# A change to a kernel

A Trainium2 kernel in raw Bass. Each change is traced through the code before it is run; then its result is given, and at the end why.

## The inputs

From the reference program:

~~~python
kernel_name = 'mk_early_fusion_d1_tok_img768_r4_7f7ecd'
~~~

The reference program's inputs, by name, type and shape:

~~~text
x: float32 [16, 3, 224, 224]
txt: float32 [16, 512, 192]
L0_tok_W: float32 [192, 768]
L0_tok_b: float32 [192]
L0_attn_W_in: float32 [192, 902]
L0_attn_conv_w: float32 [512, 4]
L0_attn_conv_b: float32 [512]
L0_attn_dt_bias: float32 [6]
L0_attn_A_log: float32 [6]
L0_attn_D: float32 [6]
L0_attn_norm_w: float32 [384]
L0_attn_W_out: float32 [384, 192]
L0_ffn_Ws: float32 [192, 9]
L0_ffn_bs: float32 [9]
L0_ffn_W1: float32 [9, 192, 768]
L0_ffn_b1: float32 [9, 768]
L0_ffn_W2: float32 [9, 768, 192]
L0_ffn_b2: float32 [9, 192]
~~~

## The kernel

This version passes the check below. Parts that the changes do not touch are left out, as marked.

~~~python
import numpy as np
from contextlib import ExitStack
import concourse.bass as bass
from concourse import mybir
TIMES = 16
N_PATCH = 196
N_TEXT = 512
POSITIONS = N_PATCH + N_TEXT
D = 192
DK0 = 128
DK1 = D - DK0
P = 128
POS_TILE = P // TIMES
GT = 3
GROUPS = -(-POSITIONS // (POS_TILE * GT))
TILES = GROUPS * GT
TOKENS = POSITIONS * TIMES
TEXT_TILES = N_TEXT // POS_TILE
ROWS = TILES * P
# ... lines 20 to 24 left out
EXPERTS = 9
D_FF = 768
FCH = D_FF // P
SLOT = 2 * P
# ... lines 29 to 35 stand in the diff
PK = 2 * D
E_ROWS = DK1 + 2
HOT = 10
SLOTS_AT_ONCE = 6
SLOTS_AHEAD = 4
UNITS = 3
class Group:
    def __init__(self, j, r, cycle=2, text=False):
        self.j, self.r, self.cycle, self.text = j, r, cycle, text
        self.par = r % 2
    @property
    def n(self):
        return self.j * self.cycle + self.r
    def shift(self, d):
        q = self.r + d
        return Group(self.j + q // self.cycle, q % self.cycle, self.cycle, self.text)
def at_least(eng, sem, value):
    if isinstance(value, int) and value <= 0:
        return
    eng.wait_ge(sem, value)
def settle(eng, always):
    eng.sem_inc(always, 1)
class Chain:
    def __init__(self, eng, sem, n, per):
        self.eng, self.sem, self.n, self.per, self.k = eng, sem, n, per, 0
# ... lines 61 to 65 left out
    def link(self, ins):
        self.step(ins)
        self.sync()
    def done(self):
        assert self.k == self.per, (self.k, self.per)
def build_kernel(nc, x, txt, tok_W, tok_b, W_in, conv_w, conv_b, dt_bias, A_log, D_skip, norm_w, W_out,
                 Ws, bs, W1, b1, W2, b2, out):
    f32, bf16, f16, i32 = mybir.dt.float32, mybir.dt.bfloat16, mybir.dt.float16, mybir.dt.int32
    ALU, ACT, AX = mybir.AluOpType, mybir.ActivationFunctionType, mybir.AxisListType
    h_rows = nc.dram_tensor("h_rows", (ROWS, D), f32).ap()
    ffn_rows = nc.dram_tensor("ffn_rows", (ROWS, ROW_W), f32).ap()
# ... lines 77 to 80 left out
    with ctx:
# ... lines 82 to 85 left out
        def sems(name, n):
            return [sem(f"{name}{i}") for i in range(n)]
# ... lines 88 to 100 left out
        ident_h = sb("ident_h", [P, P], f16)
        magnitude, magnitude_all, bits, scale, inverse = [sb(n, [P, 4]) for n in
# ... lines 103 to 123 left out
        W1A, W1B, W1D, W1E = [w_h[:, i * E1W:(i + 1) * E1W].rearrange("p (e f) -> p e f", e=EXPERTS) for i in range(4)]
        W2hi, W2lo = [w_h[:, 4 * E1W + i * E2W:4 * E1W + (i + 1) * E2W].rearrange("p (e c d) -> p e c d", e=EXPERTS, c=FCH)
# ... lines 126 to 132 left out
        RB = 2 * 3 * 14
        ET = N_PATCH // 2
# ... lines 135 to 138 left out
        zeros = w_all[:, o + 4 * D:o + 6 * D]
# ... lines 140 to 149 left out
        arena = sb("arena", [P, ARENA])
# ... lines 151 to 154 left out
        class Area:
            def __init__(self, at=0):
                self.at = at
            def take(self, size, parts=P):
                a = arena[0:parts, self.at:self.at + size]
                self.at += size
                assert self.at <= ARENA, self.at
                return a
# ... lines 163 to 175 left out
        rows = [k3(r, ROW_W) for r in rows_flat]
        rows_h = [k3(r.bitcast(f16), 2 * ROW_W) for r in rows_flat]
        n32 = k3(ar.take(GT * D), D)
# ... lines 179 to 194 left out
        neg1, shift1, neg2, shift2 = [ar.take(GT) for _ in range(4)]
        st2 = ar.take(GT * 6)
        mv2 = ar.take(GT * 2)
        var2 = ar.take(GT)
        rs2 = ar.take(GT)
        ssq = ar.take(GT)
        ms = ar.take(GT)
        rsy = ar.take(GT)
        SH = GT * HEADS
        dtv, nabs, u_, den, rec, s_, w_, ser, relu, dts = [ar.take(SH) for _ in range(10)]
        A_causal = ar.take(HEADS * TIMES)
        lmax, rsum, rrec = [ar.take(GT) for _ in range(3)]
        ld_, le_, cand = [ar.take(GT * EXPERTS) for _ in range(3)]
        co = Area()
# ... lines 209 to 226 stand in the diff
        no_add = rt.take(OWN * TILES)
        to_slot = rt.take(OWN * TILES).rearrange("p (e k) -> p e k", e=OWN)
        iota_q = rt.take(P // 2).bitcast(bf16)
        iota_i16 = rt.take((SLOT_TILES + 1) // 2).bitcast(bf16)[:, 0:SLOT_TILES]
        iota_i = rt.take(SLOT_TILES)
        row_p1 = rt.take(1)
        seg0, count, before, total_e, tiles_e, tile_end, slot0 = [rt.take(OWN) for _ in range(7)]
        slot, is_pad, is_common = [rt.take(TILES) for _ in range(3)]
        slot_q, slot_i = [rt.take(TILES // 2).bitcast(bf16) for _ in range(2)]
        SL = SLOT_TILES
        at_q = [rt.take(HOT * P // 2).bitcast(bf16).rearrange("p (k q) -> p k q", q=P) for _ in range(2)]
        at_i = [rt.take(HOT * SL).bitcast(bf16).rearrange("p (k t i) -> p k t i", t=2, i=SL) for _ in range(2)]
        sums, = [rt.take(2 * SL)]
        row_f, empty, time_f, past = rt.take(SL), rt.take(SL), rt.take(SL), rt.take(SLOTS * OWN).rearrange("p (i e) -> p i e", e=OWN)
        expert_f = rt.take(SLOTS)
        ints = [rt.take(TILES).bitcast(i32) for _ in range(3)]
# ... lines 243 to 248 stand in the diff
        ld_w = sem("ld_w")
        ld_pw = sem("ld_pw")
# ... lines 251 to 263 left out
        ld_pix = sems("ld_pix", 2)
        pad_zeroed = sem("pad_zeroed")
# ... lines 266 to 280 left out
        ld_res = sems("ld_res", 2)
# ... lines 282 to 311 left out
        h2_done = sem("h2_done")
# ... lines 313 to 324 left out
        st_rows = sems("st_rows", 2)
        st_cols = sems("st_cols", 2)
        c_ready = sem("c_ready")
        e_ready = sem("e_ready")
        ld_cols = sems("ld_cols", 2)
        ld_rows = sems("ld_rows", 2)
        c1_mm = sem("c1_mm")
        c_gelu = sem("c_gelu")
        c_hi_done = sem("c_hi_done")
        c_lo_done = sem("c_lo_done")
        c2_mm = sem("c2_mm")
        c_w_done = sem("c_w_done")
        c_bias = sem("c_bias")
        base_done = sem("base_done")
        st_base = sems("st_base", 2)
        st_out = sems("st_out", 2)
# ... lines 341 to 344 left out
        hot_p = sem("hot_p")
        hot_mm = sem("hot_mm")
# ... lines 347 to 352 stand in the diff
        fx_mm = sem("fx_mm")
        fx_ev = sem("fx_ev")
        hid_mm = sem("hid_mm")
        gelu_done = sem("gelu_done")
        hi_done = sem("hi_done")
        lo_done = sem("lo_done")
        two_mm = sem("two_mm")
        mix_done = sem("mix_done")
# ... lines 361 to 382 left out
        O_BANK, O_COL = (1, 1, 0), (0, D, 0)
# ... lines 384 to 387 left out
        def valid(group, total=GROUPS):
            n = group.n
            return not isinstance(n, int) or 0 <= n < total
# ... lines 391 to 397 stand in the diff
            with eng.Fori(loop0 // cycle, loop1 // cycle) as j:
                for r in range(cycle):
                    step(Group(j, r, cycle))
            for n in range(loop1, last):
                step(Group(n // cycle, n % cycle, cycle))
        def patch_pipeline(eng, step, besides=None):
# ... lines 404 to 409 left out
            return n // 2 - 2 if isinstance(n, int) and 4 <= n < SPLIT_END and n % 2 == 0 else None
        def low_of(group):
# ... lines 412 to 423 stand in the diff
            return 2 if isinstance(group.n, int) and group.n == GROUPS - 1 else GT
        def loop_ended(eng):
            for r in range(2):
                eng.wait_ge(st_rows[r], 16 * (GROUPS // 2))
                eng.wait_ge(st_cols[r], 16 * (GROUPS // 2))
            eng.wait_ge(lg_mm, GROUPS)
# ... lines 430 to 439 stand in the diff
            g = G_m[:, k, :].rearrange("p (n j) -> p n j", j=TIMES).unsqueeze(1).to_broadcast([P, HEADS, POS_TILE, TIMES])
            d = decay.rearrange("p (k h j) -> p k h j", k=GT, h=HEADS)[:, k].unsqueeze(2).to_broadcast([P, HEADS, POS_TILE, TIMES])
            return eng.tensor_tensor(M_all[:, k].rearrange("p h (n j) -> p h n j", j=TIMES), g, d, ALU.mult)
        @block.sync
        def _(sp):
# ... lines 445 to 447 left out
            def load_pix(group):
                for u in range(2):
                    row0 = group.n * RB
                    if not isinstance(row0, int):
                        row0 = sp.snap(row0)
                    at_least(sp, pix_cut, group.n * 2 + u - 1)
                    sp.dma_start(pix[u], x_blocks[bass.ds(row0, RB), u * HALF:(u + 1) * HALF]).then_inc(ld_pix[u], 16)
            def load_stage(e):
                one = lambda ap: ap[bass.ds(e, 1)].rearrange("a p f -> p (a f)") if len(ap.shape) == 3 else ap[bass.ds(e, 1)]
                sp.dma_start(stage[:, 0:D_FF], one(W1[:, 0:DK0, :])).then_inc(ld_stage, 16)
                for i in range(2):
                    sp.dma_start(stage[i * DK1:(i + 1) * DK1, D_FF:2 * D_FF], one(W1[:, DK0:D, :])).then_inc(ld_stage, 16)
                sp.dma_start(stage[:, 2 * D_FF:STAGE].rearrange("p (a c d) -> p a c d", a=1, d=D),
                             W2.rearrange("e (c p) d -> p e c d", p=P)[:, bass.ds(e, 1)]).then_inc(ld_stage, 16)
            load_pix(Group(0, 1))
            def patch_step(s):
# ... lines 464 to 466 left out
                if valid(prv, 8):
                    for b in range(2):
# ... lines 469 to 472 left out
                        sp.dma_start(emb_rows[:, bass.ds(entry, 1)], hp[b].unsqueeze(1)).then_inc(st_emb[b], 16)
# ... lines 474 to 476 left out
            def load_tokens(dst, group, done):
                text = isinstance(group.n, int) and group.n * GT < TEXT_TILES or not isinstance(group.n, int) and group.text
                for k in range(GT):
                    tile = group.n * GT + k
                    if text and (not isinstance(tile, int) or tile < TEXT_TILES):
                        n0 = tile * POS_TILE
                        if not isinstance(n0, int):
                            n0 = sp.snap(n0)
                        sp.dma_start(dst[:, k, :], txt[:, bass.ds(n0, POS_TILE), :].rearrange("b n d -> n b d")).then_inc(done, 16)
                    else:
                        row0 = tile * P
                        if not isinstance(row0, int):
                            row0 = sp.snap(row0)
                        sp.dma_start(dst[:, k, :], h_rows[bass.ds(row0, P), :]).then_inc(done, 16)
            def load_h(group):
                at_least(sp, x32_done, group.n - 1)
# ... lines 493 to 505 stand in the diff
                    row0 = sp.snap(row0)
                at_least(sp, t3_ev, 3 * (group.n + 1))
                sp.dma_start(n_cols[bass.ds(row0, P), :], n_turned).then_inc(st_cols[group.par], 16)
            def step(group):
                if valid(group.shift(-3)):
# ... lines 511 to 540 left out
            sp.wait_ge(pad_zeroed, 32)
            sp.wait_ge(st_emb[0], 16 * 8)
            sp.wait_ge(st_emb[1], 16 * 8)
            def load_cols(group):
                row0 = group.n * P
                if not isinstance(row0, int):
                    row0 = sp.snap(row0)
                at_least(sp, c1_mm, 3 * (group.n - 1))
                sp.dma_start(c_cols[group.par].rearrange("p a t -> p (a t)"), n_cols[bass.ds(row0, P), :]).then_inc(ld_cols[group.par], 16)
                sp.dma_start(c_E[group.par][0:DK1, :], n_cols[bass.ds(row0, DK1), 2 * GT * P:3 * GT * P]).then_inc(ld_cols[group.par], 16)
            def row_block(group):
                row0 = group.n * (GT * P)
                if not isinstance(row0, int):
                    row0 = sp.snap(row0)
                n = tiles_of(group)
                return ffn_rows[bass.ds(row0, n * P), :].rearrange("(k p) d -> p k d", p=P), c_rows[group.par][:, 0:n]
            def load_c_rows(group):
# ... lines 558 to 568 stand in the diff
                    n0 = tile * POS_TILE + (N_PATCH if tile < TEXT_TILES else -N_TEXT)
                    n = POS_TILE if tile < TEXT_TILES else min(POS_TILE, N_PATCH - n0)
                    sp.dma_start(out[:, n0:n0 + n, :].rearrange("b n d -> n b d"),
                                 c_rows[group.par][0:n * TIMES, k, 0:D]).then_inc(st_out[group.par], 16)
            def common_step(group):
                nxt, prv = group.shift(1), group.shift(-1)
                if group.n < 0:
                    load_cols(nxt)
                    load_cols(group.shift(2))
                if valid(prv):
                    store_base(prv)
                    store_out(prv)
                if group.n >= 0 and valid(group.shift(2)):
                    load_cols(group.shift(2))
                if valid(nxt):
                    load_c_rows(nxt)
            for n in range(SPLIT_END, GROUPS):
                step(Group(n // 2, n % 2))
            for r in range(2):
                sp.wait_ge(st_rows[r], 16 * 2)
# ... lines 589 to 600 left out
            for n in range(SLOTS):
# ... lines 602 to 604 left out
                sp.dma_start(b2_row[t.r], b2_rows[bass.ds(e, 1), :].to_broadcast([P, D])).then_inc(f_bias[t.r], 16)
            for k in range(2):
                for r in range(2):
                    sp.wait_ge(f_out[k][r], 16 * ((SLOTS - r + 1) // 2))
        @block.gpsimd
        def _(pool):
            pool.memset(zeros, 0.0).then_inc(prep_g, 1)
# ... lines 612 to 617 left out
            pool.memset(minus_half[:, :], -0.5).then_inc(prep_g, 1)
            pool.wait_ge(prep_g, 6)
# ... lines 620 to 626 stand in the diff
                               pattern=[[-1, P]], channel_multiplier=1).then_inc(prep_g, 1)
            pool.affine_select(out=causal[:, :], in_=causal[:, :], compare_op=ALU.is_ge, fill=0.0, base=0,
                               pattern=[[1, P]], channel_multiplier=-1).then_inc(prep_g, 1)
            pool.wait_ge(prep_g, 9)
            pool.affine_select(out=later[:, :], in_=later[:, :], compare_op=ALU.is_ge, fill=0.0, base=TIMES - 1,
# ... lines 632 to 638 left out
            for dst, rows_ in ((Wa, W_in[0:DK0, :]), (Wb[0:DK1], W_in[DK0:D, :]), (Wb[DK1:P], W_in[DK0:D, :])):
                pool.dma_start(dst[:, 0:768], rows_[:, 0:768]).then_inc(ld_w, 16)
                pool.dma_start(dst[:, PROJ:IN_W], rows_[:, 768:896]).then_inc(ld_w, 16)
                pool.dma_start(dst[:, 768:PROJ], rows_[:, 896:902]).then_inc(ld_w, 16)
# ... lines 643 to 657 left out
            def power(src, dst, sem_, group, scale, ready, count, times=1.0):
# ... lines 659 to 661 left out
                neg, shift, mean = {id(rs1): (neg1, shift1, mv1), id(rs2): (neg2, shift2, mv2), id(rsy): (None, None, None)}[id(dst)]
# ... lines 663 to 674 left out
            def step(group):
                nxt, prv, pp, p3, after = group.shift(1), group.shift(-1), group.shift(-2), group.shift(-3), group.shift(2)
# ... lines 677 to 711 left out
            pool.iota(iota_q, [[1, P]], base=0, channel_multiplier=0, allow_small_or_imprecise_dtypes=True).then_inc(rt_g, 1)
            pool.iota(iota_i, [[1, SL]], base=0, channel_multiplier=0, allow_small_or_imprecise_dtypes=True).then_inc(rt_g, 1)
            pool.iota(iota_i16, [[1, SL]], base=0, channel_multiplier=0, allow_small_or_imprecise_dtypes=True).then_inc(rt_g, 1)
            pool.iota(row_p1, [[1, 1]], base=1, channel_multiplier=1, allow_small_or_imprecise_dtypes=True).then_inc(rt_g, 1)
# ... lines 716 to 719 left out
            for j in range(TILES // HOT):
                hot, k0 = at_i[j % 2], j * HOT
                pool.wait_ge(hot_i, j + 1)
                pool.tensor_tensor(hot[:, :, 0, :], hot[:, :, 1, :], iota_i16[:, k0:k0 + HOT].unsqueeze(2).to_broadcast([P, HOT, SL]), ALU.mult).then_inc(hot_k, 1)
# ... lines 724 to 733 stand in the diff
                    i = 2 * t.n + k
# ... lines 735 to 740 stand in the diff
                    pool.wait_ge(mix_done, i + 1)
                    pool.indirect_dma_start(out_rows, bass.IndirectOffsetOnAxis(ap=out_ids[:, i:i + 1], axis=0),
                                            mixed[t.par][k], None,
                                            bounds_check=TOKENS - 1, oob_is_err=False).then_inc(f_out[k][t.par], 16)
            def slot_step(t):
                if slot_valid(t.shift(SLOTS_AHEAD)):
                    gather(t.shift(SLOTS_AHEAD))
                if slot_valid(t.shift(-1)):
                    scatter(t.shift(-1))
            slot_pipeline(slot_step)
        @block.scalar
        def _(act):
# ... lines 753 to 758 left out
            def bias_rows():
                act.wait_ge(bias_v, 2)
                for r in range(2):
                    act.dma_start(WiE[DK1 + r:DK1 + r + 1, :], in_bias_h[:, r, :]).then_inc(ld_bias, 16)
# ... lines 763 to 772 left out
            def step(group):
                nxt, prv, pp, p3 = group.shift(1), group.shift(-1), group.shift(-2), group.shift(-3)
# ... lines 775 to 804 left out
                def move_split(AC, DD, E, sem_):
                    act.activation(AC, ps[:, 0, 0:384].bitcast(f16).rearrange("p (a k t) -> p a k t", a=2, k=GT), ACT.Copy).then_inc(sem_, 1)
                    src = ps[:, 1, 0:192].bitcast(f16).rearrange("p (k t) -> p k t", k=GT)
                    act.activation(DD, src, ACT.Copy).then_inc(sem_, 1)
                    act.activation(E[0:DK1], src[0:DK1], ACT.Copy).then_inc(sem_, 1)
# ... lines 810 to 814 left out
                tanh(1)
                if valid(p3):
# ... lines 817 to 823 stand in the diff
                if valid(nxt):
                    at_least(act, ln1_p, 4 * (nxt.n + 1))
# ... lines 826 to 833 left out
                if valid(group):
# ... lines 835 to 839 left out
                    act.activation(u_, nabs, ACT.Exp, scale=-1.0).then_inc(u_done, 1)
# ... lines 841 to 863 left out
                if valid(p3):
                    at_least(act, lg_read, p3.n + 1)
                    act.activation(le_, ld_, ACT.Exp, scale=inv_logit[:, 0:1]).then_inc(sm_exp, 1)
# ... lines 867 to 869 left out
                if e is not None:
                    act.activation(W2hi[:, e].rearrange("p c d -> p (c d)"), stage[:, 2 * D_FF:STAGE], ACT.Identity, scale=scale[:, 3:4]).then_inc(cv_hi, 1)
            pipeline(act, step, loop0=SPLIT_END, last=FIRST_LAST)
            def common_step(group):
                if valid(group):
                    w = tiles_of(group) * P
                    for i in range(GT):
                        b = c_pair(group, i)
                        if isinstance(group.n, int) and group.n == 0 and i == 0:
                            act.wait_ge(y2_done, GT * GROUPS)
                            act.wait_ge(G_mm, GROUPS)
                        at_least(act, c1_mm, GT * group.n + i + 1)
                        at_least(act, c_lo_done, GT * group.n + i - 1)
                        act.activation(c_g32[b][:, :, 0:w], ps[:, C_BANK[b]:C_BANK[b] + 2, 0:w], ACT.Gelu, scale=inv_h[:, 0:1]).then_inc(c_gelu, 1)
                        at_least(act, c_gelu, GT * group.n + i + 1)
# ... lines 885 to 890 stand in the diff
                        u = UNITS * t.n + i
                        act.wait_ge(hid_mm, u + 1)
                        at_least(act, lo_done, u - UNITS + 1)
                        act.activation(g32[i], ps[:, hid_bank(t, i), :], ACT.Gelu, scale=inv_h[:, 0:1]).then_inc(gelu_done, 1)
                        act.wait_ge(gelu_done, u + 1)
                        at_least(act, two_mm, 2 * (t.n - 1))
                        act.activation(g_hi[t.par][:, 2 * i:2 * i + 2, :], g32[i].rearrange("p (c t) -> p c t", c=2), ACT.Identity,
                                       scale=g_scale[:, 0:1]).then_inc(hi_done, 1)
            slot_pipeline(slot_step)
        @block.vector
        def _(dve):
# ... lines 902 to 912 left out
                dve.tensor_copy(*pix_move(group, u, 2, *WP_BANKS[2])).then_inc(pix_ev_v, 1)
            ch = Chain(dve, prep_v, 0, 0)
# ... lines 915 to 920 stand in the diff
            dve.wait_ge(prep_pe, 1)
            for n, bank in enumerate((0, 7, 4)):
# ... lines 923 to 970 left out
            def round_up(src_a, src_b, bias, bias_hl, by, out_):
                A, B, DD, E = out_
                sc.step(dve.tensor_scalar(A[:, :], src_a, by, None, ALU.mult))
                sc.step(dve.tensor_scalar(DD[:, :], src_b, by, None, ALU.mult))
            def rest_a(src_a, src_b, bias, bias_hl, by, out_):
                A, B, DD, E = out_
                sc.link(dve.tensor_scalar(bias_hl[0], bias, by[0:1], None, ALU.mult))
                sc.step(dve.scalar_tensor_tensor(B[:, :], src_a, by, A[:, :], ALU.mult, ALU.subtract))
            def rest_b(src_a, src_b, bias, bias_hl, by, out_):
                A, B, DD, E = out_
# ... lines 981 to 1010 left out
            def statistics(ch, st, mv, src):
                for k in range(GT):
                    ch.step(dve.bn_stats(st[:, 6 * k:6 * k + 6], src[:, k]))
                ch.sync()
                settle(dve, settled_v)
                for k in range(GT):
                    ch.step(dve.bn_aggr(mv[:, 2 * k:2 * k + 2], st[:, 6 * k:6 * k + 6]))
                ch.done()
# ... lines 1019 to 1064 left out
            def step(group):
                nxt, prv, pp, p3 = group.shift(1), group.shift(-1), group.shift(-2), group.shift(-3)
# ... lines 1067 to 1118 left out
                if ln_on:
# ... lines 1120 to 1122 left out
                    statistics(c1, st1, mv1, h_in[after.par])
                if valid(pp):
                    at_least(dve, rsy_c, 2 * (pp.n + 1))
# ... lines 1126 to 1140 stand in the diff
                if dt_on:
                    at_least(dve, u_done, group.n + 1)
                    cd.step(dve.tensor_scalar(den, u_, 2.0, None, ALU.add))
# ... lines 1144 to 1278 left out
            def name_rows():
                dve.wait_ge(hot_mm, TILES // HOT)
                rc.link(dve.tensor_copy(sums, ps[:, HOT_BANK, 0:2 * SL]))
                rc.link(dve.tensor_scalar(empty, sums[:, SL:2 * SL], 0.5, float(ROWS), ALU.is_lt, ALU.mult))
# ... lines 1283 to 1288 stand in the diff
                rc.link(dve.tensor_copy(row_f, row_tmp))
            def name_places():
                rc.step(dve.tensor_scalar(empty, row_f, N_TEXT - 0.5, -float(POSITIONS), ALU.is_gt, ALU.mult))
                rc.link(dve.tensor_scalar(sums[:, 0:SL], row_f, POSITIONS - 0.5, float(POSITIONS), ALU.is_gt, ALU.mult))
                rc.link(dve.scalar_tensor_tensor(empty, empty, float(N_PATCH), sums[:, 0:SL], ALU.add, ALU.add))
                rc.link(dve.tensor_tensor(row_f, row_f, empty, ALU.add))
                rc.link(dve.scalar_tensor_tensor(row_f, time_f, float(POSITIONS), row_f, ALU.mult, ALU.add))
                dve.tensor_copy(out_ids, row_f).then_inc(rt_done, 1)
# ... lines 1297 to 1321 left out
            def common_step(group):
                prv = group.shift(-1)
                def low_half(i):
                    if not valid(group):
                        return
                    b, w = c_pair(group, i), tiles_of(group) * P
                    at_least(dve, c_hi_done, GT * group.n + i + 1)
                    at_least(dve, c2_mm, GT * (group.n - 1))
                    dve.scalar_tensor_tensor(c_lo[group.par][:, 2 * i:2 * i + 2, 0:w], c_g32[b][:, :, 0:w], g_scale[:, 0:1],
                                             c_hi[group.par][:, 2 * i:2 * i + 2, 0:w], ALU.mult, ALU.subtract).then_inc(c_lo_done, 1)
                def add_common(k):
                    if not valid(prv) or k >= tiles_of(prv):
                        return
                    at_least(dve, c2_mm, GT * prv.n + k + 1)
                    at_least(dve, c_bias, GT * prv.n + k + 1)
                    dve.scalar_tensor_tensor(c_rows[prv.par][:, k, 0:D], ps[:, C_OUT[c_pair(prv, k)], 0:D], c_w[prv.par][:, k:k + 1],
                                             c_rows[prv.par][:, k, 0:D], ALU.mult, ALU.add).then_inc(base_done, 1)
                def add_bias():
                    if not valid(prv):
                        return
                    at_least(dve, c_w_done, 2 * (prv.n + 1))
                    for k in range(tiles_of(prv)):
                        dve.scalar_tensor_tensor(c_rows[prv.par][:, k, 0:D], b2_common[:, :], c_w[prv.par][:, k:k + 1],
                                                 c_rows[prv.par][:, k, 0:D], ALU.mult, ALU.add).then_inc(c_bias, 1)
                if valid(prv):
                    n = tiles_of(prv)
                    at_least(dve, ld_rows[prv.par], 16 * (prv.j + 1))
                    at_least(dve, base_done, GT * (prv.n - 1))
                    at_least(dve, st_base[prv.par], 16 * prv.j)
                    w_now = weights[:, bass.ds(prv.n * GT, n)]
                    w_route = c_rows[prv.par][:, 0:n, D:D + 1].rearrange("p k a -> p (k a)")
                    dve.tensor_scalar(c_w[prv.par][:, 0:n], w_now, neg_inv_out[:, 0:1], inv_out[:, 0:1], ALU.mult, ALU.add).then_inc(c_w_done, 1)
                    dve.tensor_scalar(w_route, w_now, inv_out[:, 0:1], None, ALU.mult).then_inc(c_w_done, 1)
                low_half(0)
                add_bias()
                low_half(1)
                add_common(0)
                add_common(1)
                low_half(2)
                route_step(group)
                add_common(2)
            drain_and_common(dve, step, common_step)
            def slot_step(t):
                nxt, prv = t.shift(1), t.shift(-1)
                def low_half(i):
                    if not slot_valid(t):
                        return
                    dve.wait_ge(hi_done, UNITS * t.n + i + 1)
                    at_least(dve, two_mm, 2 * (t.n - 1))
                    cs = slice(2 * i, 2 * i + 2)
                    dve.scalar_tensor_tensor(g_lo[t.par][:, cs, :], g32[i].rearrange("p (c t) -> p c t", c=2), g_scale[:, 0:1],
                                             g_hi[t.par][:, cs, :], ALU.mult, ALU.subtract).then_inc(lo_done, 1)
                low_half(0)
                low_half(1)
# ... lines 1376 to 1398 stand in the diff
            pe.wait_ge(prep_g, 3)
            pe.wait_ge(ld_pw, 16)
            pw = patch_W.rearrange("p a (i q c) -> p a i q c", i=2, c=3)
            for c, bank in enumerate((0, 7, 4)):
# ... lines 1403 to 1410 left out
            def patch_step(s):
# ... lines 1412 to 1430 left out
                if valid(prv, 8):
                    at_least(pe, pix_ev_a, 2 * (prv.n + 1))
                    at_least(pe, pix_ev_v, 2 * (prv.n + 1))
                    for b in range(2):
# ... lines 1435 to 1439 left out
                        for f in range(2):
                            for m in range(6):
                                c, u = m // 2, m % 2
                                col = (b * 3 + c) * N_PATCH + f * ET
# ... lines 1444 to 1451 left out
            def step(group, between=None):
                nxt, prv, pp, p3 = group.shift(1), group.shift(-1), group.shift(-2), group.shift(-3)
                par = group.par
                def split_T(src, sem_):
                    AC, DD = ps[:, 0, :].bitcast(f16), ps[:, 1, :].bitcast(f16)
# ... lines 1457 to 1600 left out
            def common_step(group, only=None):
                prv = group.shift(-1)
                def first_layer(i):
# ... lines 1604 to 1606 left out
                    T, E = c_cols[group.par], c_E[group.par]
# ... lines 1608 to 1620 left out
                def second_layer(k):
# ... lines 1622 to 1628 left out
                    for c in range(FCH):
                        hi, lo = c_hi[prv.par][:, c, k * P:(k + 1) * P], c_lo[prv.par][:, c, k * P:(k + 1) * P]
# ... lines 1631 to 1647 left out
            pe.wait_ge(c_ready, 1)
            step(Group(FIRST_LAST // 2, FIRST_LAST % 2), lambda: common_step(Group(0, 0), 0))
# ... lines 1650 to 1698 stand in the diff
        'L0_ffn_b1', 'L0_ffn_W2', 'L0_ffn_b2']
_OUTS = [((TIMES, POSITIONS, D), 'float32')]
# ... lines 1701 to 1717 left out
~~~

## The check

Each version is built for the chip and then run in the instruction-level simulator with its race detector on. The run must end, and the outputs must be finite and agree with the reference within bounds. A version can fail by a data race, a semaphore race, a deadlock, NaN or inf, wrong values, a read of memory that it has not written, or a refusal by the build. The simulator fills memory that was never written with NaN and refuses most reads of bytes that still belong to an earlier tile.

## Change 1, to the kernel above

~~~diff
--- before.py
+++ after.py
@@ -29,7 +29,8 @@
 OWN = EXPERTS - 1
 SLOTS = (TOKENS + OWN * (SLOT - 1)) // SLOT
 SLOT_TILES = SLOTS * (SLOT // P)
-ROW_W = 2 * D + 1
+HALF_W = D + 1
+ROW_W = 2 * HALF_W
 EPS = 1e-5
 LOG1P_TERMS = 7
 X_SCALE = 2.0 ** 10
@@ -209,18 +210,29 @@
         c_cols = [co.take(3 * GT * P // 2).bitcast(f16).rearrange("p (a t) -> p a t", a=3) for _ in range(2)]
         c_E = [co.take(GT * P // 2).bitcast(f16) for _ in range(2)]
         c_rows = [k3(co.take(GT * (D + 1)), D + 1) for _ in range(2)]
+        CO_G32 = co.at
         c_g32 = [co.take(2 * GT * P).rearrange("p (a t) -> p a t", a=2) for _ in range(2)]
+        CO_HI = co.at
+        CO_LO = CO_HI + 2 * (FCH * GT * P // 2)
         c_hi, c_lo = [[co.take(FCH * GT * P // 2).bitcast(f16).rearrange("p (c t) -> p c t", c=FCH) for _ in range(2)] for _ in range(2)]
         c_w = [co.take(GT) for _ in range(2)]
-        ex = Area()
+        ex = Area(co.at)
         tok_row = [[ex.take(ROW_W) for _ in range(2)] for _ in range(SLOTS_AT_ONCE)]
         tok_h = [[t.bitcast(f16) for t in pair_] for pair_ in tok_row]
-        fT = [ex.take(3 * SLOT // 2).bitcast(f16).rearrange("p (i t) -> p i t", i=3) for _ in range(2)]
-        g32 = [ex.take(2 * SLOT) for _ in range(UNITS)]
-        g_hi, g_lo = [[ex.take(FCH * SLOT // 2).bitcast(f16).rearrange("p (c t) -> p c t", c=FCH) for _ in range(2)] for _ in range(2)]
-        mixed = [[ex.take(D) for _ in range(2)] for _ in range(2)]
         b2_row = [ex.take(D) for _ in range(SLOTS_AT_ONCE)]
-        rt = Area(max(co.at, ex.at))
+        turned = lambda ap: ap.bitcast(f16).rearrange("p (i t) -> p i t", i=3)
+        halves = lambda ap: ap.bitcast(f16).rearrange("p (c t) -> p c t", c=FCH)
+        TURNED, HALVES = 3 * SLOT // 2, FCH * SLOT // 2
+        first_free, hi_free, late, last_free = Area(CO_G32), Area(CO_LO), Area(CO_HI + FCH * GT * P // 2 - 384), Area(CO_LO + HALVES)
+        fT = [None, turned(first_free.take(TURNED))]
+        g32 = [first_free.take(2 * SLOT) for _ in range(UNITS)]
+        assert first_free.at <= late.at
+        g_hi, g_lo = [halves(hi_free.take(HALVES)), None], [halves(late.take(HALVES)), None]
+        g_hi[1], g_lo[1] = halves(late.take(HALVES)), halves(last_free.take(HALVES))
+        mixed = [[last_free.take(D) for _ in range(2)] for _ in range(2)]
+        assert late.at <= CO_LO and last_free.at <= co.at
+        rt = Area(ex.at)
+        fT[0] = turned(rt.take(TURNED))
         fE = [rt.take(SLOT // 2).bitcast(f16) for _ in range(2)]
         onehot = rt.take(OWN * TILES).rearrange("p (e k) -> p e k", e=OWN)
         running = rt.take(OWN * TILES)
@@ -243,6 +255,8 @@
         cnt_i = rt.take(OWN).bitcast(i32)
         row_ids = rt.take(SL).bitcast(i32)
         row_tmp = rt.take(SL).bitcast(i32)
+        half_f = rt.take(2 * SLOTS_AHEAD)
+        half_ids = [rt.take(2 * SLOTS_AHEAD).bitcast(i32) for _ in range(2)]
         out_ids = rt.take(SL).bitcast(i32)
         expert_ids = rt.take(SLOTS).bitcast(i32)
         ps = ctx.enter_context(nc.psum_tensor("ps", [P, 8, 512], f32))
@@ -347,6 +361,7 @@
         rt_count = sem("rt_count")
         rt_done = sem("rt_done")
         f_rows = sems("f_rows", SLOTS_AT_ONCE)
+        f_base = sems("f_base", SLOTS_AHEAD)
         f_bias = sems("f_bias", SLOTS_AT_ONCE)
         bias_added = sem("bias_added")
         f_out = [sems(f"f_out{k}_", 2) for k in range(2)]
@@ -391,7 +406,7 @@
         LOOP0, LOOP1 = 8, 28
         SPLIT_END = 2 * EXPERTS + 4
         C_LOOP0, C_LOOP1 = 22, 28
-        HID_BANK = (0, 1, 2, 3, 7)
+        HID_BANK = (0, 7, 1, 2, 3)
         def pipeline(eng, step, first=-1, loop0=LOOP0, loop1=LOOP1, last=GROUPS + 3, cycle=2):
             for n in range(first, loop0):
                 step(Group(n // cycle, n % cycle, cycle))
@@ -412,12 +427,13 @@
             n = group.n
             return n // 2 - 2 if isinstance(n, int) and 4 <= n < SPLIT_END and n % 2 == 1 else None
         FIRST_LAST = GROUPS + 1
+        COMMON_LAST = GROUPS - 1
         def drain_and_common(eng, step, common, ended=None):
             step(Group(FIRST_LAST // 2, FIRST_LAST % 2))
             step(Group((FIRST_LAST + 1) // 2, (FIRST_LAST + 1) % 2))
             if ended:
                 ended(eng)
-            pipeline(eng, common, 0, C_LOOP0, C_LOOP1, GROUPS + 1)
+            pipeline(eng, common, 0, C_LOOP0, C_LOOP1, COMMON_LAST)
         def lg_bank(group):
             return 0 if isinstance(group.n, int) and group.n > FIRST_LAST else LG_BANK
         def tiles_of(group):
@@ -430,10 +446,12 @@
         def c_pair(group, i):
             return (GT * group.par + i) % 2
         def slot_pipeline(step):
-            for n in range(-1 - SLOTS_AHEAD, SLOTS + 2):
+            for n in range(0, SLOTS + 2):
                 step(Group(n // SLOTS_AT_ONCE, n % SLOTS_AT_ONCE, SLOTS_AT_ONCE))
         def slot_valid(group):
             return 0 <= group.n < SLOTS
+        def fx_bank(t):
+            return 1 if t.n == 0 else 4
         def hid_bank(t, i):
             return HID_BANK[(UNITS * t.n + i) % len(HID_BANK)]
         def form_M(eng, k):
@@ -493,13 +511,13 @@
                 load_tokens(h_in[group.par], group, ld_h[group.par])
             def load_res(group):
                 at_least(sp, st_rows[group.par], 16 * group.j)
-                load_tokens(rows[group.par][:, :, D:2 * D], group, ld_res[group.par])
+                load_tokens(rows[group.par][:, :, HALF_W:HALF_W + D], group, ld_res[group.par])
             def store_rows(group):
                 row0 = group.n * (GT * P)
                 if not isinstance(row0, int):
                     row0 = sp.snap(row0)
                 at_least(sp, nlo_done, group.n + 1)
-                sp.dma_start(ffn_rows[bass.ds(row0, GT * P), 0:2 * D].rearrange("(k p) d -> p k d", p=P), rows[group.par][:, :, 0:2 * D]).then_inc(st_rows[group.par], 16)
+                sp.dma_start(ffn_rows[bass.ds(row0, GT * P), 0:HALF_W + D].rearrange("(k p) d -> p k d", p=P), rows[group.par][:, :, 0:HALF_W + D]).then_inc(st_rows[group.par], 16)
             def store_cols(group):
                 row0 = group.n * P
                 if not isinstance(row0, int):
@@ -558,11 +576,11 @@
                 dram, rows_ = row_block(group)
                 at_least(sp, st_base[group.par], 16 * group.j)
                 at_least(sp, st_out[group.par], 16 * GT * group.j)
-                sp.dma_start(rows_[:, :, 0:D], dram[:, :, D:2 * D]).then_inc(ld_rows[group.par], 16)
+                sp.dma_start(rows_[:, :, 0:D], dram[:, :, HALF_W:HALF_W + D]).then_inc(ld_rows[group.par], 16)
             def store_base(group):
                 dram, rows_ = row_block(group)
                 at_least(sp, base_done, GT * group.n + tiles_of(group))
-                sp.dma_start(dram[:, :, D:ROW_W], rows_).then_inc(st_base[group.par], 16)
+                sp.dma_start(dram[:, :, HALF_W:ROW_W], rows_).then_inc(st_base[group.par], 16)
             def store_out(group):
                 for k in range(tiles_of(group)):
                     tile = group.n * GT + k
@@ -620,7 +638,7 @@
             pool.tensor_copy(ident_h[:, :], ident[:, :]).then_inc(prep_g, 1)
             pool.dma_start(h_rows[TOKENS:ROWS, :].rearrange("(p a) d -> p (a d)", p=96),
                            zeros[0:96, :]).then_inc(pad_zeroed, 16)
-            pool.dma_start(ffn_rows[ROWS - P:ROWS, D:ROW_W], zeros[:, 0:D + 1]).then_inc(pad_zeroed, 16)
+            pool.dma_start(ffn_rows[ROWS - P:ROWS, HALF_W:ROW_W], zeros[:, 0:HALF_W]).then_inc(pad_zeroed, 16)
             blocks = [[-TIMES, POS_TILE], [0, TIMES]]
             up_blocks = [[TIMES, POS_TILE], [0, TIMES]]
             pool.affine_select(out=later[:, :], in_=later[:, :], compare_op=ALU.is_gt, fill=0.0, base=0,
@@ -724,10 +742,13 @@
                 pool.wait_ge(hot_k, j + 1)
                 pool.tensor_scalar(hot[:, :, 1, :], hot[:, :, 1, :], row_p1, None, ALU.mult).then_inc(hot_p, 1)
             pool.wait_ge(rt_done, 1)
-            pool.wait_ge(st_base[0], 16 * (GROUPS // 2))
-            pool.wait_ge(st_base[1], 16 * (GROUPS // 2))
-            pool.wait_ge(st_out[0], 16 * GT * (GROUPS // 2))
-            pool.wait_ge(st_out[1], 16 * (GT * (GROUPS // 2) - 1))
+            half_rows = ffn_rows.rearrange("r (h w) -> (r h) w", h=2)
+            def fetch(t, h, done):
+                for k in range(2):
+                    i = 2 * t.n + k
+                    pool.indirect_dma_start(tok_row[t.r][k][:, h * HALF_W:(h + 1) * HALF_W], None, half_rows,
+                                            bass.IndirectOffsetOnAxis(ap=half_ids[h][:, i:i + 1], axis=0),
+                                            bounds_check=2 * ROWS - 1, oob_is_err=False).then_inc(done, 16)
             def gather(t):
                 at_least(pool, mix_done, 2 * (t.n - SLOTS_AT_ONCE + 1))
                 for k in range(2):
@@ -735,6 +756,14 @@
                     pool.indirect_dma_start(tok_row[t.r][k], None, ffn_rows,
                                             bass.IndirectOffsetOnAxis(ap=row_ids[:, i:i + 1], axis=0),
                                             bounds_check=ROWS - 1, oob_is_err=False).then_inc(f_rows[t.r], 16)
+            for n in range(SLOTS_AHEAD):
+                fetch(Group(0, n, SLOTS_AT_ONCE), 0, f_rows[n])
+            pool.wait_ge(st_base[0], 16 * (GROUPS // 2))
+            pool.wait_ge(st_base[1], 16 * (GROUPS // 2))
+            pool.wait_ge(st_out[0], 16 * GT * (GROUPS // 2))
+            pool.wait_ge(st_out[1], 16 * (GT * (GROUPS // 2) - 1))
+            for n in range(SLOTS_AHEAD):
+                fetch(Group(0, n, SLOTS_AT_ONCE), 1, f_base[n])
             def scatter(t):
                 for k in range(2):
                     i = 2 * t.n + k
@@ -817,7 +846,7 @@
                     at_least(act, ln2_p, 4 * (p3.n + 1))
                     at_least(act, nlo_done, p3.n)
                     for k in range(GT):
-                        last = act.activation(n32[:, k, :], rows[p3.par][:, k, D:2 * D], ACT.Identity, scale=rs2[:, k:k + 1], bias=shift2[:, k:k + 1])
+                        last = act.activation(n32[:, k, :], rows[p3.par][:, k, HALF_W:HALF_W + D], ACT.Identity, scale=rs2[:, k:k + 1], bias=shift2[:, k:k + 1])
                     last.then_inc(n32_done, 1)
                     at_least(act, n32_done, p3.n + 1)
                     act.activation(rows_h[p3.par][:, :, 0:D], n32, ACT.Copy).then_inc(nhi_done, 1)
@@ -885,6 +914,7 @@
                         at_least(act, c2_mm, GT * (group.n - 1))
                         act.activation(c_hi[group.par][:, 2 * i:2 * i + 2, 0:w], c_g32[b][:, :, 0:w], ACT.Identity, scale=g_scale[:, 0:1]).then_inc(c_hi_done, 1)
             drain_and_common(act, step, common_step)
+            common_step(Group(COMMON_LAST // 2, COMMON_LAST % 2))
             def slot_step(t):
                 if slot_valid(t):
                     for i in range(UNITS):
@@ -915,6 +945,8 @@
             mx = Chain(dve, mx_v, 0, 0)
             sc = Chain(dve, sc_v, 0, 0)
             dve.memset(ones[:, :], 1.0)
+            for r in range(2):
+                dve.memset(rows[r][:, :, D:HALF_W], 0.0)
             dve.memset(xE[DK1:E_ROWS], X_SCALE)
             dve.memset(nE[DK1:E_ROWS], X_SCALE).then_inc(prep_x, 1)
             cut(Group(0, 0))
@@ -1126,15 +1158,15 @@
                     at_least(dve, ld_res[pp.par], 16 * GT * (pp.j + 1))
                     for k in range(GT):
                         at_least(dve, o_mm, 3 * pp.n + max(k + 1, 2))
-                        dve.scalar_tensor_tensor(rows[pp.par][:, k, D:2 * D], ps[:, O_BANK[k], O_COL[k]:O_COL[k] + D], rsy[:, k:k + 1],
-                                                 rows[pp.par][:, k, D:2 * D], ALU.mult, ALU.add).then_inc(h2_done, 1)
+                        dve.scalar_tensor_tensor(rows[pp.par][:, k, HALF_W:HALF_W + D], ps[:, O_BANK[k], O_COL[k]:O_COL[k] + D], rsy[:, k:k + 1],
+                                                 rows[pp.par][:, k, HALF_W:HALF_W + D], ALU.mult, ALU.add).then_inc(h2_done, 1)
                 y_first(0)
                 y_second(0)
                 if valid(pp):
                     c2 = Chain(dve, ln2_c, pp.n, 6)
                     at_least(dve, ln2_p, 4 * pp.n)
                     at_least(dve, h2_done, 3 * (pp.n + 1))
-                    statistics(c2, st2, mv2, rows[pp.par][:, :, D:2 * D])
+                    statistics(c2, st2, mv2, rows[pp.par][:, :, HALF_W:HALF_W + D])
                 if e is not None:
                     dve.scalar_tensor_tensor(W1E[0:DK1, e, :], stage[0:DK1, D_FF:2 * D_FF], scale[0:DK1, 2:3], W1D[0:DK1, e, :], ALU.mult, ALU.subtract)
                 silu(2)
@@ -1283,6 +1315,10 @@
                 rc.link(dve.scalar_tensor_tensor(row_f, sums[:, 0:SL], float(P), sums[:, SL:2 * SL], ALU.mult, ALU.add))
                 rc.link(dve.scalar_tensor_tensor(row_f, row_f, -1.0, empty, ALU.add, ALU.add))
                 rc.link(dve.tensor_copy(row_ids, row_f))
+                rc.link(dve.tensor_scalar(half_f, row_f[:, 0:2 * SLOTS_AHEAD], 2.0, None, ALU.mult))
+                rc.link(dve.tensor_copy(half_ids[0], half_f))
+                rc.link(dve.tensor_scalar(half_f, half_f, 1.0, None, ALU.add))
+                rc.link(dve.tensor_copy(half_ids[1], half_f))
                 rc.link(dve.tensor_scalar(row_tmp, row_ids, TIMES - 1, None, ALU.bitwise_and))
                 rc.link(dve.tensor_copy(time_f, row_tmp))
                 rc.link(dve.tensor_scalar(row_tmp, row_ids, 4, None, ALU.logical_shift_right))
@@ -1376,23 +1412,28 @@
                 if slot_valid(nxt):
                     dve.wait_ge(fx_mm, nxt.n + 1)
                     at_least(dve, hid_mm, UNITS * (nxt.n - 1))
-                    fx = ps[:, 4, 0:3 * SLOT // 2].bitcast(f16).rearrange("p (i t) -> p i t", i=3)
+                    fx = ps[:, fx_bank(nxt), 0:3 * SLOT // 2].bitcast(f16).rearrange("p (i t) -> p i t", i=3)
                     dve.tensor_copy(fT[nxt.par], fx)
                     dve.tensor_copy(fE[nxt.par][0:DK1, :], fx[0:DK1, 2]).then_inc(fx_ev, 1)
                 if slot_valid(prv):
                     dve.wait_ge(f_rows[prv.r], 32 * (prv.j + 1))
+                    if prv.n < SLOTS_AHEAD:
+                        dve.wait_ge(f_base[prv.n], 32)
                     dve.wait_ge(f_bias[prv.r], 16 * (prv.j + 1))
                     for k in range(2):
-                        base = tok_row[prv.r][k][:, D:2 * D]
-                        dve.scalar_tensor_tensor(base, b2_row[prv.r], tok_row[prv.r][k][:, 2 * D:ROW_W], base, ALU.mult, ALU.add).then_inc(bias_added, 1)
+                        base = tok_row[prv.r][k][:, HALF_W:HALF_W + D]
+                        dve.scalar_tensor_tensor(base, b2_row[prv.r], tok_row[prv.r][k][:, HALF_W + D:ROW_W], base, ALU.mult, ALU.add).then_inc(bias_added, 1)
                 low_half(2)
                 if slot_valid(prv):
                     for k in range(2):
                         dve.wait_ge(two_mm, 2 * prv.n + k + 1)
                         dve.wait_ge(bias_added, 2 * prv.n + k + 1)
                         at_least(dve, f_out[k][prv.par], 16 * (prv.n // 2))
-                        dve.scalar_tensor_tensor(mixed[prv.par][k], ps[:, 5 + k, 0:D], tok_row[prv.r][k][:, 2 * D:ROW_W],
-                                                 tok_row[prv.r][k][:, D:2 * D], ALU.mult, ALU.add).then_inc(mix_done, 1)
+                        dve.scalar_tensor_tensor(mixed[prv.par][k], ps[:, 5 + k, 0:D], tok_row[prv.r][k][:, HALF_W + D:ROW_W],
+                                                 tok_row[prv.r][k][:, HALF_W:HALF_W + D], ALU.mult, ALU.add).then_inc(mix_done, 1)
+            slot_step(Group(-1, SLOTS_AT_ONCE - 1, SLOTS_AT_ONCE))
+            common_step(Group(COMMON_LAST // 2, COMMON_LAST % 2))
+            common_step(Group(GROUPS // 2, GROUPS % 2))
             slot_pipeline(slot_step)
         @block.tensor
         def _(pe):
@@ -1650,49 +1691,68 @@
             common_step(Group(0, 0), 1)
             step(Group((FIRST_LAST + 1) // 2, (FIRST_LAST + 1) % 2))
             common_step(Group(0, 0), 2)
-            pipeline(pe, common_step, 1, C_LOOP0, C_LOOP1, GROUPS + 1)
+            pipeline(pe, common_step, 1, C_LOOP0, C_LOOP1, COMMON_LAST)
             pe.wait_ge(rt_done, 1)
             pe.wait_ge(e_ready, 1)
             def load_expert(t):
                 return pe.value_load(expert_ids[0:1, bass.ds(t.n, 1)], min_val=1, max_val=EXPERTS - 1)
             expert_of = [None, None]
+            def hidden(t, units):
+                if not slot_valid(t):
+                    return
+                if units[0] == 0:
+                    expert_of[t.par] = load_expert(t)
+                    pe.wait_ge(fx_ev, t.n + 1)
+                e = expert_of[t.par]
+                T, E = fT[t.par], fE[t.par][0:E_ROWS, :]
+                for i in units:
+                    at_least(pe, gelu_done, UNITS * t.n + i + 1 - len(HID_BANK))
+                    if t.n == 0 and i == 1:
+                        pe.wait_ge(c_gelu, GT * GROUPS)
+                    if t.n == 1 and i == 0:
+                        pe.wait_ge(base_done, GT * GROUPS - 1)
+                    for a in range(2):
+                        c = 2 * i + a
+                        o = ps[:, hid_bank(t, i), a * SLOT:(a + 1) * SLOT]
+                        for m, (W, n, r) in enumerate(((W1A, P, T[:, 0]), (W1A, P, T[:, 1]), (W1B, P, T[:, 0]), (W1D, P, T[:, 2]), (W1E, E_ROWS, E))):
+                            last = nc.tensor.matmul(o, W[0:n, bass.ds(e, 1), c * P:(c + 1) * P], r, start=m == 0, stop=m == 4)
+                    last.then_inc(hid_mm, 1)
+            def turn_rows(t):
+                if not slot_valid(t):
+                    return
+                pe.wait_ge(f_rows[t.r], 32 * (t.j + 1))
+                at_least(pe, fx_ev, t.n)
+                fx = ps[:, fx_bank(t), 0:3 * SLOT // 2].bitcast(f16)
+                for k in range(2):
+                    for i, col in enumerate((0, D + DK1, DK0)):
+                        last = nc.tensor.transpose(fx[:, i * SLOT + k * P:i * SLOT + (k + 1) * P], tok_h[t.r][k][:, col:col + P], ident_h[:, :])
+                last.then_inc(fx_mm, 1)
+            def result(t):
+                if not slot_valid(t):
+                    return
+                ep = expert_of[t.par]
+                at_least(pe, hi_done, UNITS * (t.n + 1))
+                at_least(pe, lo_done, UNITS * (t.n + 1))
+                at_least(pe, mix_done, 2 * t.n)
+                wc = lambda W, c: W[:, bass.ds(ep, 1), c, :]
+                for c in range(FCH):
+                    for k in range(2):
+                        hi, lo = [g[t.par][:, c, k * P:(k + 1) * P] for g in (g_hi, g_lo)]
+                        o = ps[:, 5 + k, 0:D]
+                        nc.tensor.matmul(o, hi, wc(W2hi, c), start=c == 0, stop=False)
+                        nc.tensor.matmul(o, lo, wc(W2hi, c), start=False, stop=False)
+                        last = nc.tensor.matmul(o, hi, wc(W2lo, c), start=False, stop=c == FCH - 1)
+                        if c == FCH - 1:
+                            last.then_inc(two_mm, 1)
             def slot_step(t):
-                nxt, prv = t.shift(1), t.shift(-1)
-                if slot_valid(t):
-                    e = expert_of[t.par] = load_expert(t)
-                    pe.wait_ge(fx_ev, t.n + 1)
-                    T, E = fT[t.par], fE[t.par][0:E_ROWS, :]
-                    for i in range(UNITS):
-                        at_least(pe, gelu_done, UNITS * t.n + i + 1 - len(HID_BANK))
-                        for a in range(2):
-                            c = 2 * i + a
-                            o = ps[:, hid_bank(t, i), a * SLOT:(a + 1) * SLOT]
-                            for m, (W, n, r) in enumerate(((W1A, P, T[:, 0]), (W1A, P, T[:, 1]), (W1B, P, T[:, 0]), (W1D, P, T[:, 2]), (W1E, E_ROWS, E))):
-                                last = nc.tensor.matmul(o, W[0:n, bass.ds(e, 1), c * P:(c + 1) * P], r, start=m == 0, stop=m == 4)
-                        last.then_inc(hid_mm, 1)
-                if slot_valid(nxt):
-                    pe.wait_ge(f_rows[nxt.r], 32 * (nxt.j + 1))
-                    at_least(pe, fx_ev, nxt.n)
-                    fx = ps[:, 4, 0:3 * SLOT // 2].bitcast(f16)
-                    for k in range(2):
-                        for i, col in enumerate((0, D + DK1, DK0)):
-                            last = nc.tensor.transpose(fx[:, i * SLOT + k * P:i * SLOT + (k + 1) * P], tok_h[nxt.r][k][:, col:col + P], ident_h[:, :])
-                    last.then_inc(fx_mm, 1)
-                if slot_valid(prv):
-                    ep = expert_of[prv.par]
-                    at_least(pe, hi_done, UNITS * (prv.n + 1))
-                    at_least(pe, lo_done, UNITS * (prv.n + 1))
-                    at_least(pe, mix_done, 2 * prv.n)
-                    wc = lambda W, c: W[:, bass.ds(ep, 1), c, :]
-                    for c in range(FCH):
-                        for k in range(2):
-                            hi, lo = [g[prv.par][:, c, k * P:(k + 1) * P] for g in (g_hi, g_lo)]
-                            o = ps[:, 5 + k, 0:D]
-                            nc.tensor.matmul(o, hi, wc(W2hi, c), start=c == 0, stop=False)
-                            nc.tensor.matmul(o, lo, wc(W2hi, c), start=False, stop=False)
-                            last = nc.tensor.matmul(o, hi, wc(W2lo, c), start=False, stop=c == FCH - 1)
-                            if c == FCH - 1:
-                                last.then_inc(two_mm, 1)
+                hidden(t, (2,) if t.n == 0 else (0, 1, 2))
+                turn_rows(t.shift(1))
+                result(t.shift(-1))
+            first_slot = Group(0, 0, SLOTS_AT_ONCE)
+            turn_rows(first_slot)
+            common_step(Group(COMMON_LAST // 2, COMMON_LAST % 2))
+            hidden(first_slot, (0, 1))
+            common_step(Group(GROUPS // 2, GROUPS % 2))
             slot_pipeline(slot_step)
 _INS = ['x', 'txt', 'L0_tok_W', 'L0_tok_b', 'L0_attn_W_in', 'L0_attn_conv_w', 'L0_attn_conv_b', 'L0_attn_dt_bias',
         'L0_attn_A_log', 'L0_attn_D', 'L0_attn_norm_w', 'L0_attn_W_out', 'L0_ffn_Ws', 'L0_ffn_bs', 'L0_ffn_W1',
~~~

### Trace

1. Hunks in order.
- Constants: HALF_W = 193, ROW_W 385 -> 386.
- Arena: `ex` starts at `co.at`. fT[1], g32, g_hi, g_lo and mixed move over the c_g32, c_hi and c_lo bytes. fT[0] goes to rt.
- New half_f and half_ids. New semaphores f_base[4].
- HID_BANK becomes (0,7,1,2,3), and slot 0's transposes use bank 1.
- COMMON_LAST = 29; the common pipeline ends early. slot_pipeline starts at 0.
- sp: the second half of each row starts at column 193.
- pool: half-row fetches for slots 0 to 3; the st_base and st_out waits move after the h = 0 fetches.
- act: `common_step(29)` is called after the drain.
- dve: memset of column D, new half_ids, slot_step(-1) before common_step(29) and (30).
- pe: slot 0's transposes and hidden units 0 and 1 are interleaved with common steps 29 and 30.

2. Constants: POSITIONS = 708, GROUPS = 30, TILES = 90, ROWS = 11520, SLOTS = 13368 // 256 = 52, SL = 104. Group 29 has two tiles, so w = 256, and its par is 1.

3. Arena words per partition.
- c_cols ends at 1152, c_E at 1536, c_rows at 1536 + 2*579 = 2694 = CO_G32.
- c_g32[0] is 2694..3462 and c_g32[1] is 3462..4230 = CO_HI.
- c_hi[0] is ..5382, c_hi[1] ..6534 = CO_LO, c_lo[0] ..7686, c_lo[1] ..8838; co.at = 8844.
- fT[1] is 2694..3078. g32[0] is 3078..3590, g32[1] 3590..4102, g32[2] 4102..4614.
- g_lo[0] is 4998..5766, g_hi[1] 5766..6534, g_hi[0] 6534..7302, g_lo[1] 7302..8070, mixed 8070..8838.
The three printed conditions hold: 4614 <= 4998, 6534 <= 6534, 8838 <= 8844. rt starts at 14628, where it was 11916. ARENA's value is left out, so the total cannot be formed.

4. Row layout. rows_h fills f16 columns 0..383, which are words 0..191. Word 192 is written by `dve.memset(rows[r][:, :, D:HALF_W], 0.0)`. The residual is at 193..384 and the weight at 385. store_base writes 193 words from c_rows (193 wide) into `HALF_W:ROW_W`, also 193. The half-row view has 2*11520 rows of 193 words. half_ids are 2*row and 2*row + 1, at most 23039, exact in fp32. half_f is 8 wide and fetch uses i up to 7. The shapes agree.

5. Early fetches: do they read bytes still being stored? Half 0 covers columns 0..192, while store_base writes from 193, so they are disjoint. Half 1 is fetched after both st_base waits. `fetch(..., f_rows[n])` gives 2*16 = 32, which the wait `32 * (t.j + 1)` at j = 0 expects. f_base[n] also reaches 32. slot_step(0) on pool gathers slot 4 first, so slots 0 to 3 come from fetch alone. Counts close. The waits that order store_rows before rt_done lie partly in lines left out.

6. Deadlock? DVE slot_step(-1) waits fx_mm >= 1. PE issues turn_rows(first_slot) before its common_step(29), needing only f_rows[0] = 32, which pool raises after rt_done. DVE's printed prefix up to common 28 needs PE work up to common 28 only. Then PE hidden waits fx_ev >= 1, already given. `c_gelu >= 90` comes from act's common_step(29), which needs c1_mm 90 and c_lo_done 88, the latter from DVE's low_half(0) of group 29. No cycle appears.

7. g_hi[0] (6534..7302) lies on c_lo[0], read by PE second_layer of group 28. PE does this before hidden unit 0, and matmuls complete in program order, so hid_mm 1 covers it. g_lo[0] lies on c_hi[0] and c_hi[1]. DVE writes it after common_step(30), whose add_common waits c2_mm up to 89. g_hi[1] is written by ACT after hid_mm 4, which follows `pe.wait_ge(base_done, GT * GROUPS - 1)` = 89. These close.

8. g32[0], 3078..3590: is ACT's first slot write ordered after DVE's last reads of c_g32? For group 29, c_pair(29, i) = (3 + i) % 2, so units 0, 1, 2 use buffers 1, 0, 1. DVE's low_half(2) reads `c_g32[b][:, :, 0:w]` with b = 1: words 3462..3718 and 3846..4102. ACT's `act.activation(g32[i], ...)` at u = 0 writes 3078..3590. Overlap is 3462..3590. Unit 1's write, 3590..4102, overlaps both runs too.

9. What ACT waits for before that write:
- In common_step(29), i = 2: c1_mm >= 90, `c_lo_done >= 87 + 2 - 1` = 88, own c_gelu 90, c2_mm >= 84. Then c_hi_done becomes 90.
- In slot_step(0), i = 0: hid_mm >= 1 and lo_done >= -2, which is no wait.
c_lo_done = 88 covers only low_half(0) of group 29. low_half(2) is the increment to 90, and it can only start once ACT's c_hi_done is 90, just before ACT reaches the slot.

10. Can hid_mm >= 1 carry the missing order? PE's hidden(first_slot, (0, 1)), unit 0, waits fx_ev >= 1 and a non-positive gelu_done. fx_ev 1 is raised in DVE's slot_step(-1), which stands before DVE's common_step(29). PE's earlier common_step(29) does first_layer of 29 and second_layer of 28; the latter uses c_lo of 28 (c_lo_done 87). Its waits are partly left out. If second_layer(28, 2) waits for its alternating output bank, that reaches base_done 85, thus low_half(1) of 29, but low_half(2) stands later, after add_common(1). Unit 1 adds `c_gelu >= 90`, an ACT count that says nothing about DVE's read. No printed path reaches c_lo_done 90.

11. Before the change this order existed by transitivity: DVE's slot_step(-1), hence fx_ev 1, followed every DVE common step, so hid_mm 1 implied all c_lo reads complete. Moving that step ahead of common_step(29) removes it. The Trainium skill (architecture overview) says engines run independently and only semaphores order them, so DVE's read and ACT's write of words 3462..3590 are unordered. After c_hi_done 90, DVE still has low_half(2) to do while ACT needs only hid_mm 1.

12. Banks: slot 0's transposes take bank 1; unit 2 of slot 0 reuses bank 1 after fx_ev 1. Slot 1's transposes use bank 4, after c_gelu 90. C_BANK and C_OUT are left out, so bank 0 and bank 1 against the common groups stay undecided. mixed is written by DVE in slot_step(1), after c_lo[1] was read (c2_mm 89).

13. Weighing: counts, layout and waits elsewhere close. The fault found is the write-after-read between `act.activation(g32[i], ...)` of slot 0 and DVE's low_half(2) of group 29. It gives an unordered pair on any schedule, whether or not values change. The remaining doubt is an unseen PE wait. The forecast is a data race.

Verdict before the run: it fails with a data race (chance of passing: 27 in 100).

### Result

The version failed with a data race.

~~~text
RaceCondition: Single-core race (core 0)
WRITE(arena) without proper synchronization with prior op READ(arena) which is DVE instruction #2041, but this WRITE is only synchronized with DVE instructions through #2039.
Prior Instruction I-10772 : DVE TensorScalarPtr wait:S[c2_mm]>=84 out=[dt.float16@arena_set+16908:[[47896, 128], [384, 2], [1, 256]]] in=[dt.float32@arena_set+3462:[[23948, 128], [384, 2], [1, 256]], dt.float32@g_scale_set:[[1, 128], [1, 1]], dt.float16@arena_set+12300:[[47896, 128], [384, 2], [1, 256]]] op0=AluOpType.mult reverse0=False op1=AluOpType.subtract reverse1=False apply_transpose=False is_tensor_scalar_addr=False is_scalar_tensor_tensor=True is_tensor_tensor_scan=False negate_second_output=False  update:S[c_lo_done]++1
Current Instruction I-5632 : ACT Activation wait:S[hid_mm]>=1 out=[dt.float32@arena_set+3078:[[23948, 128], [1, 512]]] in=[dt.float32@ps_set:[[4096, 128], [1, 512]], 0, dt.float32@inv_h_set:[[1, 128], [1, 1]], 0] func=ActivationFunctionType.Gelu  update:S[gelu_done]++1
~~~

## Trying a fix

Step 9 found this fault. Instruction I-5632 is `g32[0]` at 3078, waiting only on `hid_mm` 1; DVE #2041, I-10772, is `low_half(2)` of group 29, reading from 3462. ACT must wait for `c_lo_done` 90, which covers all three `g32` writes.

~~~diff
--- before.py
+++ after.py
@@ -916,4 +916,5 @@
             drain_and_common(act, step, common_step)
             common_step(Group(COMMON_LAST // 2, COMMON_LAST % 2))
+            act.wait_ge(c_lo_done, GT * GROUPS)
             def slot_step(t):
                 if slot_valid(t):
~~~

Thirty groups of three increments make `c_lo_done` exactly 90, and the last belongs to the reader named. DVE reaches it with `c_hi_done` 90 and PE work of group 28, needing no slot activation, so no cycle appears. Later overlaps recounted close by printed waits. What remains is a hidden second race, in banks whose `C_BANK` and `C_OUT` are left out, or in the early row fetches; a pass is likelier than not. Chance of passing: 80 in 100.

The patched version passed the check.

The pass confirms the missing ACT wait and shows no second race hidden behind it; the patched version was not run on a chip. The patch cures the fault. `g32[0]` also covers part of `c_g32[0]`, whose reader raises 89, and the one wait covers both. It gives up any overlap of the first slot Gelu with `low_half(2)`. The same wait could stand in `slot_step` before unit 0.

## Why change 1 failed

The deciding rule, from the Trainium skill (architecture overview), is that engines run in parallel and only semaphores order them. Before the change, fx_ev 1 came after every DVE common step, and the old `g32` began at 4620 + 768 = 5388, clear of `c_g32`.

On a chip the Gelu could overwrite words that DVE has yet to read, giving wrong `c_lo` values (not run).

The trace in hindsight. The forecast was right. Steps 8 to 11 decided it.

Step 11's sentence that hid_mm 1 "implied all c_lo reads complete" holds, since PE makes those reads before the hidden units, but it names an access other than the one at stake: DVE's `low_half(2)` reads `c_g32` and `c_hi` and writes `c_lo`. The overlap with `c_g32` is new as well, so the moved step is not the whole cause.

Step 10's conditional path through base_done 85 rested on left-out PE waits; the ordering that the message does grant likely comes from that path. The patched version settles, for the simulator, the deadlock question of step 6, the arena total of step 3 and the banks of step 12. The left-out waits of step 5 are settled in the same way.

To carry over. When a change lays a new phase's buffers over an old phase's, or moves the step whose semaphore carried the order, take the first writer of each overlapped range and check that its waits, directly or through other engines, reach an increment made by or ordered after the last old access on each engine.
